# A change to a kernel

A Trainium2 kernel in raw Bass. Each change is traced through the code before it is run; then its result is given, and at the end why.

## The inputs

From the reference program:

~~~python
kernel_name = 'mk_dlrm_tower_d1_rec_r8_d11b2b'
~~~

The reference program's inputs, by name, type and shape:

~~~text
dense_ctx: float32 [512, 16]
ids: int32 [512, 32]
tbl_0: float32 [1000, 16]
tbl_1: float32 [1000, 16]
tbl_2: float32 [1250, 16]
tbl_3: float32 [125000, 16]
tbl_4: float32 [1000, 16]
tbl_5: float32 [125000, 16]
tbl_6: float32 [1250, 16]
tbl_7: float32 [125000, 16]
tbl_8: float32 [1000, 16]
tbl_9: float32 [125000, 16]
tbl_10: float32 [125000, 16]
tbl_11: float32 [125000, 16]
tbl_12: float32 [125000, 16]
tbl_13: float32 [12500, 16]
tbl_14: float32 [125000, 16]
tbl_15: float32 [1000, 16]
tbl_16: float32 [12500, 16]
tbl_17: float32 [1000, 16]
tbl_18: float32 [1000, 16]
tbl_19: float32 [1250, 16]
tbl_20: float32 [1000, 16]
tbl_21: float32 [1000, 16]
tbl_22: float32 [1250, 16]
tbl_23: float32 [1000, 16]
tbl_24: float32 [1250, 16]
tbl_25: float32 [1000, 16]
tbl_26: float32 [1250, 16]
tbl_27: float32 [12500, 16]
tbl_28: float32 [1000, 16]
tbl_29: float32 [12500, 16]
tbl_30: float32 [12500, 16]
tbl_31: float32 [12500, 16]
W_top1: float32 [208, 512]
b_top1: float32 [512]
W_top2: float32 [512, 256]
b_top2: float32 [256]
W_top3: float32 [256, 1]
L0_rec_W0: float32 [32, 32, 64]
L0_rec_W1: float32 [32, 64, 64]
L0_rec_W2: float32 [32, 64, 64]
~~~

## The kernel

This version passes the check below.

~~~python
from contextlib import ExitStack
import concourse.bass as bass
from concourse import mybir
F32 = mybir.dt.float32
I32 = mybir.dt.int32
ALU = mybir.AluOpType
ACT = mybir.ActivationFunctionType
AX = mybir.AxisListType
BATCH, FIELDS, DIM = 512, 32, 16
HID = 64
P = 128
TILES = BATCH // P
TCOLS = DIM * P
CH = 512
PC = 2 * CH
KT = FIELDS * HID // P
GR = 4
UNIT = 2
UPJ = KT // UNIT
L0U = 2
DENSE = 16
HOT = ((18, 20, 22, 24), (19, 21, 23, 25), (0, 2), (17, 26), (1,))
HP, HOT_C = 125, 10
HOT_TABLES = [t for group in HOT for t in group]
COLD = [t for t in range(FIELDS) if t not in HOT_TABLES]
def hot_place(t):
    return 2 * DIM * (t % 8 // 2), t // 8, t % 2
assert all(len({hot_place(t)[0] for t in group}) == len(group) for group in HOT)
TOP1, TOP2 = 512, 256
M1, M2 = TOP1 // P, TOP2 // P
X0ROWS = FIELDS + DIM
MADE = 2
TRANSPOSE_AT = 6
ZR = 4
PZR = 2
JOBS = ("L1a", "L0b", "L2a", "L1b", "L0c", "L2b")
POOL_UNITS = {"L1a": 2, "L2a": 2, "L1b": 2, "L2b": 2}
POOL_UNITS_LAST = {"L1a": 3, "L2a": 2, "L1b": 2, "L2b": 2}
POOL_AT = {0: (), 1: (5,), 2: (4, 7), 3: (3, 5, 7)}
FIRST = 16
BETWEEN = 3
GATHERS = {"L1a": range(FIRST, FIELDS), "L2a": range(0), "L1b": range(0, 10), "L2b": range(10, FIRST)}
GRANULES = {1: (0, 1, 2, 3), 2: (2, 3, 0, 1)}
def layer(job):
    return int(job[1])
class Counts:
    def __init__(self, last):
        self.last = last
        self.jobs = [j for j in JOBS if not (last and j == "L0c")]
        self.share = POOL_UNITS_LAST if last else POOL_UNITS
        self.dve, self.pool, self.mm, at, pat, mat = {}, {}, {}, 0, 0, 0
        self.dve_ends, self.pool_ends = [], []
        for j in self.jobs:
            self.dve[j], self.pool[j] = at, pat
            self.mm[j] = mat
            if layer(j) == 0:
                self.dve_ends += [mat + n + 1 for n in range(L0U)]
                mat += L0U + 1
            else:
                for pos in range(UPJ):
                    (self.pool_ends if pos in POOL_AT[self.share[j]] else self.dve_ends).append(mat + pos + 1)
                mat += UPJ
            at += L0U if layer(j) == 0 else UPJ - self.share[j]
            pat += self.share.get(j, 0)
        self.dve_units, self.pool_units, self.mm_units = at, pat, mat
    def pool_at(self, job):
        return POOL_AT[self.share[job]]
    def units(self, job):
        n = {True: 0, False: 0}
        for pos in range(UPJ):
            on_pool = pos in self.pool_at(job)
            yield pos, GRANULES[layer(job)][pos // 2], pos % 2, on_pool, n[on_pool]
            n[on_pool] += 1
    def job_number(self, job, i):
        return 6 * i + 2 + self.jobs.index(job)
    def dve_before(self, job, i):
        return L0U + i * BODY.dve_units + self.dve[job]
    def pool_before(self, job, i):
        return i * BODY.pool_units + self.pool[job]
    def used(self, job, i, granule):
        return self.mm_before(job, i) + 2 * GRANULES[layer(job)].index(granule) + 2
    def job_end(self, job, i):
        n = L0U if layer(job) == 0 else UPJ - self.share[job]
        return self.dve_before(job, i) + n, self.pool_before(job, i) + self.share.get(job, 0)
    def mm_before(self, job, i):
        return L0U + 1 + i * BODY.mm_units + self.mm[job]
    def mm_end(self, job, i):
        return self.mm_before(job, i) + (L0U + 1 if layer(job) == 0 else UPJ)
    def mm_when_free(self, job, n, on_pool, i):
        mine, before, ring = (self.pool_ends, BODY.pool_ends, PZR) if on_pool else (self.dve_ends, BODY.dve_ends, ZR)
        u = (self.pool if on_pool else self.dve)[job] + n - ring
        off = mine[u] if u >= 0 else max(before[u] - BODY.mm_units, -L0U)
        return L0U + 1 + i * BODY.mm_units + off
BODY, LAST = Counts(False), Counts(True)
assert BODY.dve_units % ZR == 0 and BODY.pool_units % PZR == 0
assert sorted(t for ts in GATHERS.values() for t in ts) == list(range(FIELDS))
def pair_of(job, i):
    return 2 * i + "abc".index(job[2])
def program(nc, dense_ctx, ids, tables, w_top1, b_top1, w_top2, b_top2, w_top3, w0, w1, w2, out):
    ctx = ExitStack()
    with ctx:
        def sb(name, shape, dt=F32):
            return ctx.enter_context(nc.sbuf_tensor(name, shape, dt))
        def sem(name):
            return ctx.enter_context(nc.semaphore(name))
        x0_dram = nc.dram_tensor("x0_dram", (TILES, X0ROWS, TCOLS), F32)
        w0_h2 = nc.dram_tensor("w0_h2", (FIELDS, 2 * FIELDS, HID), F32)
        w0_m2 = nc.dram_tensor("w0_m2", (X0ROWS, FIELDS, HID), F32)
        idx0 = sb("idx0", [P, FIELDS], I32)
        idx = sb("idx", [P, FIELDS], I32)
        emb = sb("emb", [P, FIELDS * DIM])
        dctx = sb("dctx", [P, DENSE])
        ident = sb("ident", [P, P])
        x0t = sb("x0t", [P, 4, P])
        rep = sb("rep", [P, PC])
        shf = sb("shf", [P, 4, PC])
        bc = sb("bc", [P, 6, GR, PC])
        z = sb("z", [P, ZR, UNIT, PC])
        pz = sb("pz", [P, PZR, UNIT, PC])
        z16 = sb("z16", [P, PC])
        xdup = sb("xdup", [P, 2, PC])
        xs = sb("xs", [P, 2, CH])
        zp = sb("zp", [P, 3, 2, P])
        zin = sb("zin", [P, 3, P])
        dense_t = sb("dense_t", [DENSE, P])
        h1 = sb("h1", [P, M1, P])
        h2 = sb("h2", [P, M2, P])
        yrow = sb("yrow", [1, P])
        w0s = sb("w0s", [P, 4, HID])
        w16s = sb("w16s", [P, HID])
        w0a = pz[:, 1, 0, 0:4 * HID].rearrange("p (t k) -> p t k", k=HID)
        w0b = pz[:, 1, 0, 4 * HID:8 * HID].rearrange("p (t k) -> p t k", k=HID)
        w16a = pz[0:DIM, 1, 0, 8 * HID:9 * HID]
        w16b = pz[0:DIM, 1, 0, 9 * HID:10 * HID]
        bc_flat = bc.rearrange("p s t c -> p (s t c)")
        used = 0
        def borrow(words):
            nonlocal used
            used += words
            assert used <= 6 * GR * PC
            return bc_flat[0:HP, used - words:used]
        ids_bc = borrow(P * FIELDS).bitcast(I32).rearrange("p (b t) -> p b t", t=FIELDS)
        row_no = borrow(2 * HOT_C).bitcast(I32).rearrange("p (k c) -> p k c", k=2)
        hot_c = {t: tables[t].shape[0] // HP for t in HOT_TABLES}
        assert all(tables[t].shape[0] == HP * c and c <= HOT_C for t, c in hot_c.items())
        hot_sizes = sorted(set(hot_c.values()))
        assert len(hot_sizes) <= 2
        hot_rows = {t: borrow(c * DIM).rearrange("p (c d) -> p c d", d=DIM) for t, c in hot_c.items()}
        odd_words = sum(c for t, c in hot_c.items() if t % 2) * 2 * DIM
        hot_odd = borrow(odd_words).rearrange("p (c d) -> p c d", d=2 * DIM)
        odd_at = {}
        for t in HOT_TABLES:
            if t % 2:
                odd_at[t] = sum(hot_c[u] for u in odd_at)
        onehot = {t: borrow(c * P).rearrange("p (c b) -> p c b", b=P) for t, c in hot_c.items()}
        used += GR * P
        assert used <= 6 * GR * PC
        pick = bc_flat[:, used - GR * P:used]
        wl = sb("wl", [P, 2, KT, HID])
        wt1 = sb("wt1", [P, 3, TOP1])
        wt1d = sb("wt1d", [DENSE, TOP1])
        wt2 = sb("wt2", [P, M1, TOP2])
        wt3 = sb("wt3", [P, M2])
        bt1 = sb("bt1", [P, M1])
        bt2 = sb("bt2", [P, M2])
        y_ps = ctx.enter_context(nc.psum_tensor("y_ps", [P, 2, CH], F32))
        x_ps = ctx.enter_context(nc.psum_tensor("x_ps", [P, 2, PC], F32))
        t_ps = ctx.enter_context(nc.psum_tensor("t_ps", [P, 4, P], F32))
        m_ps = ctx.enter_context(nc.psum_tensor("m_ps", [P, 4, P], F32))
        hot_ps = [m_ps[:, :, :], y_ps[:, 1, :].rearrange("p (q b) -> p q b", b=P)]
        ids_loaded = sem("ids_loaded")
        ids0_loaded = sem("ids0_loaded")
        ids1_loaded = sem("ids1_loaded")
        dctx_loaded = sem("dctx_loaded")
        ids_spread = sem("ids_spread")
        hot_loaded = [sem(f"hot_loaded{n}") for n in range(len(HOT))]
        hot_zeroed = sem("hot_zeroed")
        numbered = sem("numbered")
        onehot_made = sem("onehot_made")
        hot_mm = sem("hot_mm")
        hot_shifted = sem("hot_shifted")
        hot_summed = sem("hot_summed")
        gathered = sem("gathered")
        x0_transposed = sem("x0_transposed")
        x0t_ready = sem("x0t_ready")
        x0_stored = sem("x0_stored")
        l0_loaded = [sem(f"l0_loaded{n}") for n in range(L0U)]
        l0_first = [sem(f"l0_first{t}") for t in range(4)]
        rep_loaded = sem("rep_loaded")
        pick_ready = sem("pick_ready")
        repeated = sem("repeated")
        first_made = sem("first_made")
        bc_loaded = [sem(f"bc_loaded{n}") for n in range(6)]
        z_made = sem("z_made")
        z16_made = sem("z16_made")
        pz_made = sem("pz_made")
        x_ready = sem("x_ready")
        xdup_ready = sem("xdup_ready")
        xs_ready = sem("xs_ready")
        dsum_done = sem("dsum_done")
        zin_ready = sem("zin_ready")
        h1_mm = sem("h1_mm")
        h1_ready = sem("h1_ready")
        h2_mm = sem("h2_mm")
        h2_ready = sem("h2_ready")
        y_mm = sem("y_mm")
        contracted = sem("contracted")
        y_copied = sem("y_copied")
        y_stored = sem("y_stored")
        dense_transposed = sem("dense_transposed")
        dense_ready = sem("dense_ready")
        zeroed = sem("zeroed")
        ident_ready = sem("ident_ready")
        w0_copied = sem("w0_copied")
        w0_loaded = sem("w0_loaded")
        w0_summed = sem("w0_summed")
        w_loaded = sem("w_loaded")
        wt_loaded = sem("wt_loaded")
        def bc_slot(pair_parity, granule):
            return granule + (4 * pair_parity if granule < 2 else 0)
        def bc_count(job, i, granule):
            second = "abc".index(job[2])
            return 32 * (i + 1) if granule < 2 else 32 * (2 * i + second + 1)
        def parity(job):
            return "abc".index(job[2]) % 2
        made_inc = 32 // (2 * GR)
        zero_list = [zp[:], zin[:], z16[:], w16s[:]]
        block = ctx.enter_context(nc.Block())
        @block.sync
        def _(sp):
            def load_l0(base, loaded=[l0_loaded[t // UNIT] for t in range(4)], rep_loaded=l0_loaded[0]):
                sp.dma_start(rep[:, :], bass.AP(x0_dram, base, [[0, 4], [TCOLS, FIELDS], [1, PC]])).then_inc(rep_loaded, 16)
                for t in range(4):
                    if t == UNIT:
                        sp.dma_start(z16[0:DIM, :], bass.AP(x0_dram, base + DIM * TCOLS, [[TCOLS, DIM], [1, PC]])).then_inc(loaded[t], 16)
                    sp.dma_start(shf[:, t, :], bass.AP(x0_dram, base + 4 * t * TCOLS,
                                                       [[TCOLS, 4], [TCOLS, FIELDS], [1, PC]])).then_inc(loaded[t], 16)
            def load_bc(base, half, granule):
                slot = bc_slot(half, granule)
                for j in range(2):
                    sp.dma_start(bc[HID * j:HID * (j + 1), slot, :, :],
                                 bass.AP(x0_dram, base + j * TCOLS if j else base, [[0, HID], [2 * TCOLS, GR], [1, PC]])).then_inc(bc_loaded[slot], 16)
            def start(tile, half, granule=0):
                return tile * (X0ROWS * TCOLS) + (half * PC + 2 * GR * granule * TCOLS)
            sp.dma_start(idx0[:, :], ids[0:P, :]).then_inc(ids0_loaded, 16)
            sp.dma_start(ids_bc, bass.AP(ids.tensor, 0, [[0, HP], [FIELDS, P], [1, FIELDS]])).then_inc(ids_spread, 16)
            for n, group in enumerate(HOT):
                for t in group:
                    sp.dma_start(hot_rows[t], tables[t].rearrange("(p c) d -> p c d", p=HP)).then_inc(hot_loaded[n], 16)
            sp.dma_start(idx[:, :], ids[P:2 * P, :]).then_inc(ids1_loaded, 16)
            sp.dma_start(w0_h2[:, 0:FIELDS, :], w0).then_inc(w0_copied, 16)
            sp.dma_start(w0_h2[:, FIELDS:2 * FIELDS, :], w0).then_inc(w0_copied, 16)
            sp.dma_start(w0_m2[0:FIELDS, :, :], w0).then_inc(w0_copied, 16)
            sp.dma_start(w0_m2[FIELDS:X0ROWS, :, :], w0[0:DIM, :, :]).then_inc(w0_copied, 16)
            for n, w in enumerate((w1, w2)):
                for j in range(2):
                    sp.dma_start(wl[HID * j:HID * (j + 1), n, :, :],
                                 w.rearrange("(t j) h k -> j h t k", j=2)[j]).then_inc(w_loaded, 16)
            sp.wait_ge(w0_copied, 4 * 16)
            for j in range(4):
                rows = slice(FIELDS * j, FIELDS * (j + 1))
                sp.dma_start(w0a[rows, :, :], bass.AP(w0_h2, j * HID, [[(2 * FIELDS + 1) * HID, FIELDS], [4 * HID, 4], [1, HID]])).then_inc(w0_loaded, 16)
                sp.dma_start(w0b[rows, :, :], bass.AP(w0_m2, j * FIELDS * HID, [[(FIELDS + 1) * HID, FIELDS], [4 * FIELDS * HID, 4], [1, HID]])).then_inc(w0_loaded, 16)
            sp.dma_start(w16a, bass.AP(w0_h2, DIM * HID, [[(2 * FIELDS + 1) * HID, DIM], [1, HID]])).then_inc(w0_loaded, 16)
            sp.dma_start(w16b, bass.AP(w0_m2, DIM * FIELDS * HID, [[(FIELDS + 1) * HID, DIM], [1, HID]])).then_inc(w0_loaded, 16)
            for c in range(2):
                sp.dma_start(wt1[HID * c:HID * (c + 1), :, :], w_top1[0:3 * HID, :].rearrange("(l k) n -> k l n", l=3)).then_inc(wt_loaded, 16)
            sp.dma_start(wt1d[:, :], w_top1[3 * HID:3 * HID + DENSE, :]).then_inc(wt_loaded, 16)
            sp.dma_start(wt2[:, :, :], w_top2.rearrange("(t p) n -> p t n", p=P)).then_inc(wt_loaded, 16)
            with nc.allow_non_contiguous_dma(reason="a few hundred words, once"):
                sp.dma_start(wt3[:, :], w_top3.rearrange("(t p) o -> p (t o)", p=P)).then_inc(wt_loaded, 16)
                sp.dma_start(bt1[:, :], b_top1.rearrange("(t p) -> p t", p=P)).then_inc(wt_loaded, 16)
                sp.dma_start(bt2[:, :], b_top2.rearrange("(t p) -> p t", p=P)).then_inc(wt_loaded, 16)
            sp.wait_ge(x0_stored, 2 * 16)
            sp.wait_ge(zeroed, 1 + len(zero_list))
            load_l0(start(0, 0), l0_first, rep_loaded)
            for g in range(4):
                if g != MADE:
                    load_bc(start(0, 0, g), 0, g)
            sp.wait_ge(repeated, 2 * GR)
            def body(i, c):
                sp.wait_ge(contracted, c.mm_before("L1a", i))
                sp.dma_start(dctx[:, :], dense_ctx[bass.ds(i * P, P), :]).then_inc(dctx_loaded, 16)
                load_l0(start(i, 1))
                load_bc(start(i, 1, 0), 1, 0)
                load_bc(start(i, 1, 1), 1, 1)
                if not c.last:
                    sp.wait_ge(gathered, 16 * (len(COLD) + FIELDS * (i + 1)))
                    sp.dma_start(idx[:, :], ids[bass.ds((i + 2) % TILES * P, P), :]).then_inc(ids_loaded, 16)
                for g in (2, 3):
                    sp.wait_ge(contracted, c.used("L2a", i, g))
                    load_bc(start(i, 1, g), 1, g)
                if c.last:
                    return
                sp.wait_ge(x0_stored, 2 * 16 * (i + 2))
                load_l0(start(i + 1, 0))
                sp.wait_ge(contracted, c.mm_end("L2a", i))
                load_bc(start(i + 1, 0, 0), 0, 0)
                load_bc(start(i + 1, 0, 1), 0, 1)
                for g in (2, 3):
                    sp.wait_ge(contracted, c.used("L2b", i, g))
                    load_bc(start(i + 1, 0, g), 0, g)
            with sp.Fori(0, TILES - 1) as i:
                body(i, BODY)
            body(TILES - 1, LAST)
            sp.wait_ge(y_stored, 16 * (TILES + 1))
        @block.gpsimd
        def _(pool):
            pool.memset(ident[:, :], 0.0).then_inc(zeroed, 1)
            for t in zero_list:
                pool.memset(t, 0.0).then_inc(zeroed, 1)
            pool.memset(xs[:, 1, :], 0.0).then_inc(xs_ready, 1)
            pool.memset(dense_t[:, :], 0.0).then_inc(dense_ready, 1)
            pool.wait_ge(zeroed, 1)
            pool.affine_select(out=ident[:, :], in_=ident[:, :], compare_op=ALU.not_equal, fill=1.0,
                               base=0, pattern=[[-1, P]], channel_multiplier=1).then_inc(ident_ready, 1)
            for k, c in enumerate(hot_sizes):
                pool.iota(row_no[:, k, 0:c], pattern=[[1, c]], base=0, channel_multiplier=c).then_inc(numbered, 1)
            def gather(ts, idx=idx):
                for t in ts:
                    pool.indirect_dma_start(out=emb[:, DIM * t:DIM * (t + 1)], out_offset=None, in_=tables[t],
                                            in_offset=bass.IndirectOffsetOnAxis(ap=idx[:, t:t + 1], axis=0)).then_inc(gathered, 16)
            pool.wait_ge(hot_zeroed, 1)
            pool.wait_ge(ids0_loaded, 16)
            gather(COLD, idx0)
            pool.wait_ge(ids1_loaded, 16)
            pool.wait_ge(x0_transposed, 1)
            gather(range(FIRST))
            def body(i, c):
                for job in ("L1a", "L2a", "L1b", "L2b"):
                    src = layer(job) - 1
                    if c.share[job]:
                        pool.wait_ge(xdup_ready, 2 * pair_of(job, i) + src + 1)
                    for _, g, half, on_pool, n in c.units(job):
                        if not on_pool:
                            continue
                        slot = (c.pool[job] + n) % PZR
                        bslot = bc_slot(parity(job), g)
                        if n == 1 and not c.last:
                            if job == "L1b":
                                pool.wait_ge(ids_loaded, 16 * (i + 1))
                                pool.wait_ge(x0_transposed, i + 2)
                        pool.wait_ge(bc_loaded[bslot], bc_count(job, i, g))
                        pool.wait_ge(contracted, c.mm_when_free(job, n, True, i))
                        pool.tensor_tensor(out=pz[:, slot, :, :],
                                           in0=xdup[:, src, None, :].broadcast_to([P, UNIT, PC]),
                                           in1=bc[:, bslot, UNIT * half:UNIT * (half + 1), :], op=ALU.mult).then_inc(pz_made, 1)
                        if n == 0 and job == "L1a" and not c.last:
                            gather(GATHERS[job][:BETWEEN])
                    if c.last:
                        continue
                    if job[2] == "a":
                        gather(GATHERS[job][BETWEEN if job == "L1a" else 0:])
                    else:
                        with pool.If(i < TILES - 2):
                            gather(GATHERS[job])
            with pool.Fori(0, TILES - 1) as i:
                body(i, BODY)
            body(TILES - 1, LAST)
        @block.vector
        def _(dve):
            def l0_units(p, slot0, free):
                for n in range(L0U):
                    dve.wait_ge(l0_loaded[n], 3 * 16 * p)
                    dve.wait_ge(contracted, free[n])
                    dve.tensor_tensor(out=z[:, (slot0 + n) % ZR, :, :], in0=rep[:, None, :].broadcast_to([P, UNIT, PC]),
                                      in1=shf[:, UNIT * n:UNIT * (n + 1), :], op=ALU.mult).then_inc(z_made, 1)
                dve.tensor_tensor(out=z16[0:DIM, :], in0=rep[0:DIM, :], in1=z16[0:DIM, :], op=ALU.mult).then_inc(z16_made, 1)
            def dsum(number, par, lay, pr):
                dve.wait_ge(xs_ready, number + 1)
                dve.tensor_reduce(out=zp[:, lay, pr, :], in_=xs[:, par, :].rearrange("p (d b) -> p b d", b=P),
                                  op=ALU.add, axis=AX.X).then_inc(dsum_done, 1)
            def zadd(lay, number, mlps):
                dve.wait_ge(dsum_done, number + 1)
                if mlps is not None:
                    dve.wait_ge(h1_mm, mlps)
                dve.tensor_tensor(out=zin[:, lay, :], in0=zp[:, lay, 0, :], in1=zp[:, lay, 1, :], op=ALU.add).then_inc(zin_ready, 1)
            for area in (emb[:, :], hot_odd, hot_ps[0], hot_ps[1]):
                dve.memset(area, 0.0).then_inc(hot_zeroed, 1)
            dve.wait_ge(numbered, len(hot_sizes))
            dve.wait_ge(ids_spread, 16)
            for t in HOT_TABLES:
                k, c = hot_sizes.index(hot_c[t]), hot_c[t]
                dve.tensor_tensor(out=onehot[t], in0=ids_bc[:, None, :, t].broadcast_to([HP, c, P]),
                                  in1=row_no[:, k, 0:c, None].broadcast_to([HP, c, P]), op=ALU.is_equal).then_inc(onehot_made, 1)
            dve.wait_ge(zeroed, 1 + len(zero_list))
            dve.wait_ge(w0_loaded, 10 * 16)
            dve.tensor_copy(w0s[0:FIELDS, 0, :], w0a[0:FIELDS, 0, :]).then_inc(w0_summed, 1)
            dve.tensor_tensor(out=w0s[0:FIELDS, 1:4, :], in0=w0a[0:FIELDS, 1:4, :], in1=w0b[0:FIELDS, 1:4, :], op=ALU.add).then_inc(w0_summed, 1)
            for j in range(1, 4):
                rows = slice(FIELDS * j, FIELDS * (j + 1))
                dve.tensor_tensor(out=w0s[rows, :, :], in0=w0a[rows, :, :], in1=w0b[rows, :, :], op=ALU.add).then_inc(w0_summed, 1)
            dve.tensor_tensor(out=w16s[0:DIM, :], in0=w16a, in1=w16b, op=ALU.add).then_inc(w0_summed, 1)
            dve.wait_ge(ident_ready, 1)
            dve.memset(pick, 0.0).then_inc(pick_ready, 1)
            dve.wait_ge(pick_ready, 1)
            dve.tensor_copy(pick[0:FIELDS, :].rearrange("m (r n) -> m r n", n=HID),
                            ident[0:FIELDS, 2 * GR * MADE:2 * GR * (MADE + 1), None].broadcast_to([FIELDS, 2 * GR, HID])).then_inc(pick_ready, 1)
            dve.wait_ge(hot_mm, len(HOT))
            dve.tensor_copy(x0t[:, :, :], hot_ps[0]).then_inc(hot_summed, 1)
            dve.wait_ge(hot_summed, 1)
            dve.tensor_tensor(out=x0t[:, :, :], in0=x0t[:, :, :], in1=hot_ps[1], op=ALU.add).then_inc(hot_summed, 1)
            dve.wait_ge(hot_summed, 2)
            dve.wait_ge(x0_transposed, 1)
            dve.tensor_tensor(out=x0t[:, :, :], in0=x0t[:, :, :], in1=t_ps[:, :, :], op=ALU.add).then_inc(x0t_ready, 1)
            dve.wait_ge(rep_loaded, 16)
            for t in range(4):
                dve.wait_ge(l0_first[t], 16 * (2 if t == UNIT else 1))
                if t == UNIT:
                    dve.tensor_tensor(out=z16[0:DIM, :], in0=rep[0:DIM, :], in1=z16[0:DIM, :], op=ALU.mult).then_inc(z16_made, 1)
                dve.tensor_tensor(out=z[:, t // UNIT, t % UNIT, :], in0=rep[:, :], in1=shf[:, t, :],
                                  op=ALU.mult).then_inc(z_made if t % UNIT else first_made, 1)
            dsum(1, 0, 0, 0)
            def body(i, c):
                def units(job, hooks):
                    if layer(job) == 0:
                        l0_units(pair_of(job, i), L0U + c.dve[job], [c.mm_when_free(job, n, False, i) for n in range(L0U)])
                        return
                    src = layer(job) - 1
                    dve.wait_ge(x_ready, 2 * pair_of(job, i) + src + 1)
                    for _, g, half, on_pool, n in c.units(job):
                        if on_pool:
                            continue
                        if n in hooks:
                            hooks[n]()
                        bslot = bc_slot(parity(job), g)
                        dve.wait_ge(bc_loaded[bslot], bc_count(job, i, g))
                        dve.wait_ge(contracted, c.mm_when_free(job, n, False, i))
                        dve.tensor_tensor(out=z[:, (L0U + c.dve[job] + n) % ZR, :, :],
                                          in0=x_ps[:, src, None, :].broadcast_to([P, UNIT, PC]),
                                          in1=bc[:, bslot, UNIT * half:UNIT * (half + 1), :], op=ALU.mult).then_inc(z_made, 1)
                def sums(job, lay, pr, mlps=None):
                    def run():
                        number = c.job_number(job, i)
                        dsum(number, c.jobs.index(job) % 2, lay, pr)
                        if mlps is not None:
                            zadd(lay, number, mlps)
                    return run
                def sums_before():
                    dsum(6 * i + 1, 1, 2, 1)
                    zadd(2, 6 * i + 1, None)
                units("L1a", {3: sums_before})
                units("L0b", {})
                units("L2a", {2: sums("L1a", 1, 0), 5: sums("L0b", 0, 1, i + 1)})
                units("L1b", {3: sums("L2a", 2, 0)})
                if not c.last:
                    units("L0c", {})
                    units("L2b", {2: sums("L1b", 1, 1, i + 1), 5: sums("L0c", 0, 0)})
                else:
                    units("L2b", {3: sums("L1b", 1, 1, i + 1)})
                    sums("L2b", 2, 1, i + 1)()
            with dve.Fori(0, TILES - 1) as i:
                body(i, BODY)
            body(TILES - 1, LAST)
        @block.scalar
        def _(act):
            def spread(bank, src):
                for dst, done in ((x_ps, x_ready), (xdup, xdup_ready)):
                    for c in range(2):
                        for half in range(2):
                            op = act.activation(dst[HID * half:HID * (half + 1), src, CH * c:CH * (c + 1)],
                                                y_ps[HID * c:HID * (c + 1), bank, :], ACT.Relu)
                    op.then_inc(done, 1)
            def keep(bank, par):
                act.activation(xs[:, par, :], y_ps[:, bank, :], ACT.Relu).then_inc(xs_ready, 1)
            def copy_x0(tile):
                act.wait_ge(x0_transposed, tile + 1)
                act.activation(x0t[:, :, :], t_ps[:, :, :], ACT.Copy).then_inc(x0t_ready, 1)
            def store_x0(tile):
                act.wait_ge(x0t_ready, tile + 1)
                for row, quarters in ((0, 4), (FIELDS, 2)):
                    dst = bass.AP(x0_dram, tile * (X0ROWS * TCOLS) + row * TCOLS, [[P, P], [8 * TCOLS, quarters], [1, P]])
                    act.dma_start(dst, x0t[:, 0:quarters, :]).then_inc(x0_stored, 16)
            def evac(i, c, job):
                number = c.job_number(job, i)
                par = c.jobs.index(job) % 2
                act.wait_ge(contracted, c.mm_end(job, i))
                if layer(job) < 2:
                    spread(par, layer(job))
                act.wait_ge(dsum_done, number - 1)
                keep(par, par)
            def top1(n):
                act.wait_ge(h1_mm, n + 1)
                for m in range(M1):
                    op = act.activation(h1[:, m, :], m_ps[:, m, :], ACT.Relu, bias=bt1[:, m:m + 1])
                op.then_inc(h1_ready, 1)
            def top2(n):
                act.wait_ge(h2_mm, n + 1)
                for m in range(M2):
                    op = act.activation(h2[:, m, :], m_ps[:, m, :], ACT.Relu, bias=bt2[:, m:m + 1])
                op.then_inc(h2_ready, 1)
            def top3(n, block_row):
                act.wait_ge(y_mm, n + 1)
                act.activation(yrow[:, :], m_ps[0:1, 0, :], ACT.Copy).then_inc(y_copied, 1)
                act.wait_ge(y_copied, n + 1)
                act.dma_start(out[bass.ds(block_row * P, P), :].rearrange("b o -> o b"), yrow[:, :]).then_inc(y_stored, 16)
            act.wait_ge(hot_zeroed, 2)
            for n, group in enumerate(HOT):
                act.wait_ge(hot_loaded[n], 16 * len(group))
                for t in group:
                    if t % 2:
                        act.activation(hot_odd[:, odd_at[t]:odd_at[t] + hot_c[t], DIM:2 * DIM], hot_rows[t], ACT.Copy).then_inc(hot_shifted, 1)
            store_x0(0)
            act.wait_ge(zeroed, 1 + len(zero_list))
            act.wait_ge(wt_loaded, 7 * 16)
            def keep_repeat(h):
                act.wait_ge(repeated, h + 1)
                cols = slice(CH * (h % 2), CH * (h % 2 + 1))
                act.activation(bc[:, bc_slot(0, MADE), h // 2, cols], x_ps[:, 1, cols], ACT.Copy).then_inc(bc_loaded[bc_slot(0, MADE)], made_inc)
            for h in range(6):
                keep_repeat(h)
            act.wait_ge(contracted, L0U + 1)
            keep(0, 0)
            spread(0, 0)
            for h in (6, 7):
                keep_repeat(h)
            def body(i, c):
                evac(i, c, "L1a")
                top1(i)
                evac(i, c, "L0b")
                top2(i)
                if not c.last:
                    act.wait_ge(x0_stored, 2 * 16 * (i + 1))
                    copy_x0(i + 1)
                    store_x0(i + 1)
                evac(i, c, "L2a")
                top3(i, (i + TILES - 1) % TILES)
                act.wait_ge(dense_transposed, i + 1)
                act.wait_ge(h1_mm, i + 1)
                act.activation(dense_t[:, :], m_ps[0:DENSE, 1, :], ACT.Copy).then_inc(dense_ready, 1)
                evac(i, c, "L1b")
                if not c.last:
                    evac(i, c, "L0c")
                evac(i, c, "L2b")
                act.wait_ge(y_stored, 16 * (i + 1))
            with act.Fori(0, TILES - 1) as i:
                body(i, BODY)
            body(TILES - 1, LAST)
            top1(TILES)
            top2(TILES)
            top3(TILES, TILES - 1)
        @block.tensor
        def _(pe):
            def tile_mms(bank, weights, products, start, stop):
                for c in range(2):
                    op = pe.matmul(y_ps[HID * c:HID * (c + 1), bank, :], weights, products[:, CH * c:CH * (c + 1)],
                                   start=start, stop=stop)
                return op
            def keep_warm(n):
                for _ in range(n):
                    pe.matmul(x_ps[:, 0, 0:CH], ident[:, :], zp[:, 0:2, :, :], start=True, stop=True)
            def l0_job(first, p, slot0, bank):
                for n in range(L0U):
                    pe.wait_ge(z_made, first + n + 1)
                    for t in range(UNIT):
                        op = tile_mms(bank, w0s[:, UNIT * n + t, :], z[:, (slot0 + n) % ZR, t, :], n == 0 and t == 0, False)
                    op.then_inc(contracted, 1)
                pe.wait_ge(z16_made, p + 1)
                tile_mms(bank, w16s[:, :], z16[:, :], False, True).then_inc(contracted, 1)
            def transposes(tile):
                pe.wait_ge(gathered, 16 * (len(COLD) + FIELDS * tile))
                pe.wait_ge(x0t_ready, tile)
                for q in range(4):
                    op = pe.transpose(t_ps[:, q, :], emb[:, P * q:P * (q + 1)], ident[:, :])
                op.then_inc(x0_transposed, 1)
            pe.wait_ge(ident_ready, 1)
            pe.wait_ge(zeroed, 1 + len(zero_list))
            pe.wait_ge(hot_zeroed, 4)
            done = odd = 0
            for n, group in enumerate(HOT):
                done += len(group)
                odd += sum(t % 2 for t in group)
                pe.wait_ge(hot_loaded[n], 16 * len(group))
                if odd:
                    pe.wait_ge(hot_shifted, odd)
                pe.wait_ge(onehot_made, done)
                for c in range(HOT_C):
                    for t in group:
                        if c < hot_c[t]:
                            row, q, upper = hot_place(t)
                            rows = hot_odd[:, odd_at[t] + c, :] if upper else hot_rows[t][:, c, :]
                            width = 2 * DIM if upper else DIM
                            op = pe.matmul(hot_ps[upper][row:row + width, q, :], rows, onehot[t][:, c, :], start=c == 0, stop=c == hot_c[t] - 1)
                op.then_inc(hot_mm, 1)
            transposes(0)
            keep_warm(9)
            pe.wait_ge(w0_summed, 6)
            pe.wait_ge(w_loaded, 4 * 16)
            def repeat(h):
                if h >= 2:
                    pe.wait_ge(bc_loaded[bc_slot(0, MADE)], (h - 1) * made_inc)
                cols = slice(CH * (h % 2), CH * (h % 2 + 1))
                pe.matmul(x_ps[:, 1, cols], pick[:, P * (h // 2):P * (h // 2 + 1)], rep[:, cols], start=True, stop=True).then_inc(repeated, 1)
            def l0_first_tile(t):
                pe.wait_ge(z_made if t % UNIT else first_made, t // UNIT + 1)
                op = tile_mms(0, w0s[:, t, :], z[:, t // UNIT, t % UNIT, :], t == 0, t == 3)
                if t % UNIT:
                    op.then_inc(contracted, 1)
            pe.wait_ge(pick_ready, 2)
            pe.wait_ge(rep_loaded, 16)
            for h in range(3):
                repeat(h)
            l0_first_tile(0)
            repeat(3)
            repeat(4)
            l0_first_tile(1)
            repeat(5)
            pe.wait_ge(z16_made, 1)
            tile_mms(0, w16s[:, :], z16[:, :], False, False).then_inc(contracted, 1)
            l0_first_tile(2)
            l0_first_tile(3)
            repeat(6)
            repeat(7)
            pe.wait_ge(wt_loaded, 7 * 16)
            pe.wait_ge(xdup_ready, 1)
            def mlp1_begin(n):
                pe.wait_ge(zin_ready, 3 * n)
                pe.wait_ge(dense_ready, n + 1)
                for m in range(M1):
                    cols = slice(P * m, P * (m + 1))
                    pe.matmul(m_ps[:, m, :], wt1d[:, cols], dense_t[:, :], start=m == 0, stop=False, skip_group_check=True)
                    for lay in range(2):
                        pe.matmul(m_ps[:, m, :], wt1[:, lay, cols], zin[:, lay, :], start=False, stop=False, skip_group_check=True)
            def mlp1_end(n):
                pe.wait_ge(zin_ready, 3 * n + 1)
                for m in range(M1):
                    op = pe.matmul(m_ps[:, m, :], wt1[:, 2, P * m:P * (m + 1)], zin[:, 2, :], start=False, stop=True, skip_group_check=True)
                op.then_inc(h1_mm, 1)
            def mlp1(n):
                pe.wait_ge(zin_ready, 3 * n + 1)
                pe.wait_ge(dense_ready, n + 1)
                for m in range(M1):
                    cols = slice(P * m, P * (m + 1))
                    for lay in range(3):
                        pe.matmul(m_ps[:, m, :], wt1[:, lay, cols], zin[:, lay, :], start=lay == 0, stop=False)
                    op = pe.matmul(m_ps[:, m, :], wt1d[:, cols], dense_t[:, :], start=False, stop=True)
                op.then_inc(h1_mm, 1)
            def mlp2(n):
                pe.wait_ge(h1_ready, n + 1)
                for m in range(M2):
                    for t in range(M1):
                        op = pe.matmul(m_ps[:, m, :], wt2[:, t, P * m:P * (m + 1)], h1[:, t, :], start=t == 0, stop=t == M1 - 1)
                op.then_inc(h2_mm, 1)
            def mlp3(n):
                pe.wait_ge(h2_ready, n + 1)
                for t in range(M2):
                    op = pe.matmul(m_ps[0:1, 0, :], wt3[:, t:t + 1], h2[:, t, :], start=t == 0, stop=t == M2 - 1)
                op.then_inc(y_mm, 1)
            def dense(i):
                pe.wait_ge(dctx_loaded, 16 * (i + 1))
                pe.wait_ge(y_copied, i + 1)
                pe.transpose(m_ps[0:DENSE, 1, :], dctx[:, :], ident[:, :]).then_inc(dense_transposed, 1)
            def body(i, c):
                def job(name, middle=None, at=4):
                    number = c.job_number(name, i)
                    bank = c.jobs.index(name) % 2
                    pe.wait_ge(xs_ready, number - 1)
                    if layer(name) == 0:
                        l0_job(c.dve_before(name, i), pair_of(name, i), L0U + c.dve[name], bank)
                        return
                    for pos, g, half, on_pool, n in c.units(name):
                        if pos == at and middle:
                            middle()
                        if on_pool:
                            pe.wait_ge(pz_made, c.pool_before(name, i) + n + 1)
                            src = pz[:, (c.pool[name] + n) % PZR, :, :]
                        else:
                            pe.wait_ge(z_made, c.dve_before(name, i) + n + 1)
                            src = z[:, (L0U + c.dve[name] + n) % ZR, :, :]
                        for t in range(UNIT):
                            op = tile_mms(bank, wl[:, layer(name) - 1, GR * g + UNIT * half + t, :], src[:, t, :],
                                          pos == 0 and t == 0, pos == UPJ - 1 and t == UNIT - 1)
                        op.then_inc(contracted, 1)
                job("L1a")
                mlp1(i)
                job("L0b")
                mlp2(i)
                job("L2a", middle=None if c.last else lambda: transposes(i + 1), at=TRANSPOSE_AT)
                mlp3(i)
                job("L1b", middle=lambda: dense(i))
                if not c.last:
                    job("L0c")
                job("L2b", middle=(lambda: mlp1_begin(TILES)) if c.last else None, at=UPJ - 1)
            with pe.Fori(0, TILES - 1) as i:
                body(i, BODY)
            body(TILES - 1, LAST)
            mlp1_end(TILES)
            mlp2(TILES)
            mlp3(TILES)
def kernel(**inputs):
    import numpy as np
    import concourse.bacc as bacc
    from concourse.bass_utils import run_bass_kernel_spmd
    nc = bacc.Bacc("TRN2", target_bir_lowering=False, num_devices=1, dynamic_dma_scratch_size=8192)
    arrays, args = {}, {}
    for name, value in inputs.items():
        a = np.ascontiguousarray(value)
        arrays[f"in_{name}"] = a
        args[name] = nc.dram_tensor(f"in_{name}", a.shape, mybir.dt.from_np(a.dtype), kind="ExternalInput").ap()
    out = nc.dram_tensor("out_0", (BATCH, 1), F32, kind="ExternalOutput").ap()
    program(nc, args["dense_ctx"], args["ids"], [args[f"tbl_{t}"] for t in range(FIELDS)],
            args["W_top1"], args["b_top1"], args["W_top2"], args["b_top2"], args["W_top3"],
            args["L0_rec_W0"], args["L0_rec_W1"], args["L0_rec_W2"], out)
    return run_bass_kernel_spmd(nc, [arrays], core_ids=[0]).results[0]["out_0"]
~~~

## The check

Each version is built for the chip and then run in the instruction-level simulator with its race detector on. The run must end, and the outputs must be finite and agree with the reference within bounds. A version can fail by a data race, a semaphore race, a deadlock, NaN or inf, wrong values, a read of memory that it has not written, or a refusal by the build. The simulator fills memory that was never written with NaN and refuses most reads of bytes that still belong to an earlier tile.

## Change 1, to the kernel above

~~~diff
--- before.py
+++ after.py
@@ -1,4 +1,4 @@
-from contextlib import ExitStack
+from contextlib import ExitStack, nullcontext
 import concourse.bass as bass
 from concourse import mybir
 F32 = mybir.dt.float32
@@ -44,8 +44,8 @@
 def layer(job):
     return int(job[1])
 class Counts:
-    def __init__(self, last):
-        self.last = last
+    def __init__(self, first=False, last=False):
+        self.first, self.last = first, last
         self.jobs = [j for j in JOBS if not (last and j == "L0c")]
         self.share = POOL_UNITS_LAST if last else POOL_UNITS
         self.dve, self.pool, self.mm, at, pat, mat = {}, {}, {}, 0, 0, 0
@@ -72,7 +72,7 @@
             yield pos, GRANULES[layer(job)][pos // 2], pos % 2, on_pool, n[on_pool]
             n[on_pool] += 1
     def job_number(self, job, i):
-        return 6 * i + 2 + self.jobs.index(job)
+        return len(JOBS) * i + 1 + self.jobs.index(job)
     def dve_before(self, job, i):
         return L0U + i * BODY.dve_units + self.dve[job]
     def pool_before(self, job, i):
@@ -91,7 +91,7 @@
         u = (self.pool if on_pool else self.dve)[job] + n - ring
         off = mine[u] if u >= 0 else max(before[u] - BODY.mm_units, -L0U)
         return L0U + 1 + i * BODY.mm_units + off
-BODY, LAST = Counts(False), Counts(True)
+BODY, FIRST_BODY, LAST = Counts(), Counts(first=True), Counts(last=True)
 assert BODY.dve_units % ZR == 0 and BODY.pool_units % PZR == 0
 assert sorted(t for ts in GATHERS.values() for t in ts) == list(range(FIELDS))
 def pair_of(job, i):
@@ -300,17 +300,16 @@
                 for g in (2, 3):
                     sp.wait_ge(contracted, c.used("L2b", i, g))
                     load_bc(start(i + 1, 0, g), 0, g)
-            with sp.Fori(0, TILES - 1) as i:
+            body(0, FIRST_BODY)
+            with sp.Fori(1, TILES - 1) as i:
                 body(i, BODY)
             body(TILES - 1, LAST)
-            sp.wait_ge(y_stored, 16 * (TILES + 1))
+            sp.wait_ge(y_stored, 16 * TILES)
         @block.gpsimd
         def _(pool):
             pool.memset(ident[:, :], 0.0).then_inc(zeroed, 1)
             for t in zero_list:
                 pool.memset(t, 0.0).then_inc(zeroed, 1)
-            pool.memset(xs[:, 1, :], 0.0).then_inc(xs_ready, 1)
-            pool.memset(dense_t[:, :], 0.0).then_inc(dense_ready, 1)
             pool.wait_ge(zeroed, 1)
             pool.affine_select(out=ident[:, :], in_=ident[:, :], compare_op=ALU.not_equal, fill=1.0,
                                base=0, pattern=[[-1, P]], channel_multiplier=1).then_inc(ident_ready, 1)
@@ -352,9 +351,10 @@
                     if job[2] == "a":
                         gather(GATHERS[job][BETWEEN if job == "L1a" else 0:])
                     else:
-                        with pool.If(i < TILES - 2):
+                        with nullcontext() if c.first else pool.If(i < TILES - 2):
                             gather(GATHERS[job])
-            with pool.Fori(0, TILES - 1) as i:
+            body(0, FIRST_BODY)
+            with pool.Fori(1, TILES - 1) as i:
                 body(i, BODY)
             body(TILES - 1, LAST)
         @block.vector
@@ -429,27 +429,28 @@
                         dve.tensor_tensor(out=z[:, (L0U + c.dve[job] + n) % ZR, :, :],
                                           in0=x_ps[:, src, None, :].broadcast_to([P, UNIT, PC]),
                                           in1=bc[:, bslot, UNIT * half:UNIT * (half + 1), :], op=ALU.mult).then_inc(z_made, 1)
-                def sums(job, lay, pr, mlps=None):
+                def sums(job, lay, pr, add=False):
                     def run():
                         number = c.job_number(job, i)
                         dsum(number, c.jobs.index(job) % 2, lay, pr)
-                        if mlps is not None:
-                            zadd(lay, number, mlps)
+                        if add:
+                            zadd(lay, number, None if c.first else i)
                     return run
                 def sums_before():
-                    dsum(6 * i + 1, 1, 2, 1)
-                    zadd(2, 6 * i + 1, None)
-                units("L1a", {3: sums_before})
+                    dsum(len(JOBS) * i, 1, 2, 1)
+                    zadd(2, len(JOBS) * i, None)
+                units("L1a", {} if c.first else {3: sums_before})
                 units("L0b", {})
-                units("L2a", {2: sums("L1a", 1, 0), 5: sums("L0b", 0, 1, i + 1)})
+                units("L2a", {2: sums("L1a", 1, 0), 5: sums("L0b", 0, 1, add=True)})
                 units("L1b", {3: sums("L2a", 2, 0)})
                 if not c.last:
                     units("L0c", {})
-                    units("L2b", {2: sums("L1b", 1, 1, i + 1), 5: sums("L0c", 0, 0)})
+                    units("L2b", {2: sums("L1b", 1, 1, add=True), 5: sums("L0c", 0, 0)})
                 else:
-                    units("L2b", {3: sums("L1b", 1, 1, i + 1)})
-                    sums("L2b", 2, 1, i + 1)()
-            with dve.Fori(0, TILES - 1) as i:
+                    units("L2b", {3: sums("L1b", 1, 1, add=True)})
+                    sums("L2b", 2, 1, add=True)()
+            body(0, FIRST_BODY)
+            with dve.Fori(1, TILES - 1) as i:
                 body(i, BODY)
             body(TILES - 1, LAST)
         @block.scalar
@@ -477,22 +478,22 @@
                 act.wait_ge(contracted, c.mm_end(job, i))
                 if layer(job) < 2:
                     spread(par, layer(job))
-                act.wait_ge(dsum_done, number - 1)
+                act.wait_ge(dsum_done, max(number - 1, 1) if c.first else number - 1)
                 keep(par, par)
             def top1(n):
-                act.wait_ge(h1_mm, n + 1)
+                act.wait_ge(h1_mm, n)
                 for m in range(M1):
                     op = act.activation(h1[:, m, :], m_ps[:, m, :], ACT.Relu, bias=bt1[:, m:m + 1])
                 op.then_inc(h1_ready, 1)
             def top2(n):
-                act.wait_ge(h2_mm, n + 1)
+                act.wait_ge(h2_mm, n)
                 for m in range(M2):
                     op = act.activation(h2[:, m, :], m_ps[:, m, :], ACT.Relu, bias=bt2[:, m:m + 1])
                 op.then_inc(h2_ready, 1)
             def top3(n, block_row):
-                act.wait_ge(y_mm, n + 1)
+                act.wait_ge(y_mm, n)
                 act.activation(yrow[:, :], m_ps[0:1, 0, :], ACT.Copy).then_inc(y_copied, 1)
-                act.wait_ge(y_copied, n + 1)
+                act.wait_ge(y_copied, n)
                 act.dma_start(out[bass.ds(block_row * P, P), :].rearrange("b o -> o b"), yrow[:, :]).then_inc(y_stored, 16)
             act.wait_ge(hot_zeroed, 2)
             for n, group in enumerate(HOT):
@@ -516,24 +517,30 @@
                 keep_repeat(h)
             def body(i, c):
                 evac(i, c, "L1a")
-                top1(i)
+                if not c.first:
+                    top1(i)
                 evac(i, c, "L0b")
-                top2(i)
+                if not c.first:
+                    top2(i)
                 if not c.last:
                     act.wait_ge(x0_stored, 2 * 16 * (i + 1))
                     copy_x0(i + 1)
                     store_x0(i + 1)
                 evac(i, c, "L2a")
-                top3(i, (i + TILES - 1) % TILES)
+                if not c.first:
+                    top3(i, i - 1)
                 act.wait_ge(dense_transposed, i + 1)
-                act.wait_ge(h1_mm, i + 1)
+                if not c.first:
+                    act.wait_ge(h1_mm, i)
                 act.activation(dense_t[:, :], m_ps[0:DENSE, 1, :], ACT.Copy).then_inc(dense_ready, 1)
                 evac(i, c, "L1b")
                 if not c.last:
                     evac(i, c, "L0c")
                 evac(i, c, "L2b")
-                act.wait_ge(y_stored, 16 * (i + 1))
-            with act.Fori(0, TILES - 1) as i:
+                if not c.first:
+                    act.wait_ge(y_stored, 16 * i)
+            body(0, FIRST_BODY)
+            with act.Fori(1, TILES - 1) as i:
                 body(i, BODY)
             body(TILES - 1, LAST)
             top1(TILES)
@@ -614,21 +621,21 @@
             pe.wait_ge(wt_loaded, 7 * 16)
             pe.wait_ge(xdup_ready, 1)
             def mlp1_begin(n):
-                pe.wait_ge(zin_ready, 3 * n)
-                pe.wait_ge(dense_ready, n + 1)
+                pe.wait_ge(zin_ready, 3 * n - 1)
+                pe.wait_ge(dense_ready, n)
                 for m in range(M1):
                     cols = slice(P * m, P * (m + 1))
                     pe.matmul(m_ps[:, m, :], wt1d[:, cols], dense_t[:, :], start=m == 0, stop=False, skip_group_check=True)
                     for lay in range(2):
                         pe.matmul(m_ps[:, m, :], wt1[:, lay, cols], zin[:, lay, :], start=False, stop=False, skip_group_check=True)
             def mlp1_end(n):
-                pe.wait_ge(zin_ready, 3 * n + 1)
+                pe.wait_ge(zin_ready, 3 * n)
                 for m in range(M1):
                     op = pe.matmul(m_ps[:, m, :], wt1[:, 2, P * m:P * (m + 1)], zin[:, 2, :], start=False, stop=True, skip_group_check=True)
                 op.then_inc(h1_mm, 1)
             def mlp1(n):
-                pe.wait_ge(zin_ready, 3 * n + 1)
-                pe.wait_ge(dense_ready, n + 1)
+                pe.wait_ge(zin_ready, 3 * n)
+                pe.wait_ge(dense_ready, n)
                 for m in range(M1):
                     cols = slice(P * m, P * (m + 1))
                     for lay in range(3):
@@ -636,25 +643,27 @@
                     op = pe.matmul(m_ps[:, m, :], wt1d[:, cols], dense_t[:, :], start=False, stop=True)
                 op.then_inc(h1_mm, 1)
             def mlp2(n):
-                pe.wait_ge(h1_ready, n + 1)
+                pe.wait_ge(h1_ready, n)
                 for m in range(M2):
                     for t in range(M1):
                         op = pe.matmul(m_ps[:, m, :], wt2[:, t, P * m:P * (m + 1)], h1[:, t, :], start=t == 0, stop=t == M1 - 1)
                 op.then_inc(h2_mm, 1)
             def mlp3(n):
-                pe.wait_ge(h2_ready, n + 1)
+                pe.wait_ge(h2_ready, n)
                 for t in range(M2):
                     op = pe.matmul(m_ps[0:1, 0, :], wt3[:, t:t + 1], h2[:, t, :], start=t == 0, stop=t == M2 - 1)
                 op.then_inc(y_mm, 1)
-            def dense(i):
+            def dense(i, c):
                 pe.wait_ge(dctx_loaded, 16 * (i + 1))
-                pe.wait_ge(y_copied, i + 1)
+                if not c.first:
+                    pe.wait_ge(y_copied, i)
                 pe.transpose(m_ps[0:DENSE, 1, :], dctx[:, :], ident[:, :]).then_inc(dense_transposed, 1)
             def body(i, c):
                 def job(name, middle=None, at=4):
                     number = c.job_number(name, i)
                     bank = c.jobs.index(name) % 2
-                    pe.wait_ge(xs_ready, number - 1)
+                    if not (c.first and name == "L1a"):
+                        pe.wait_ge(xs_ready, number - 1)
                     if layer(name) == 0:
                         l0_job(c.dve_before(name, i), pair_of(name, i), L0U + c.dve[name], bank)
                         return
@@ -672,16 +681,20 @@
                                           pos == 0 and t == 0, pos == UPJ - 1 and t == UNIT - 1)
                         op.then_inc(contracted, 1)
                 job("L1a")
-                mlp1(i)
+                if not c.first:
+                    mlp1(i)
                 job("L0b")
-                mlp2(i)
+                if not c.first:
+                    mlp2(i)
                 job("L2a", middle=None if c.last else lambda: transposes(i + 1), at=TRANSPOSE_AT)
-                mlp3(i)
-                job("L1b", middle=lambda: dense(i))
+                if not c.first:
+                    mlp3(i)
+                job("L1b", middle=lambda: dense(i, c))
                 if not c.last:
                     job("L0c")
                 job("L2b", middle=(lambda: mlp1_begin(TILES)) if c.last else None, at=UPJ - 1)
-            with pe.Fori(0, TILES - 1) as i:
+            body(0, FIRST_BODY)
+            with pe.Fori(1, TILES - 1) as i:
                 body(i, BODY)
             body(TILES - 1, LAST)
             mlp1_end(TILES)
~~~

### Trace

Step 1, the hunks in order.
- Import: `nullcontext` added.
- `Counts.__init__`: a `first` flag. `job_number` becomes `len(JOBS) * i + 1 + index`, one lower than before. `FIRST_BODY` added.
- sync: tile 0 peeled, loop `Fori(1, TILES - 1)`, final `y_stored` wait lowered to `16 * TILES`.
- gpsimd: memsets of `xs[:, 1, :]` (inc `xs_ready`) and of `dense_t` (inc `dense_ready`) removed. Tile 0 peeled, with `nullcontext()` in place of `pool.If`.
- vector body: `sums` takes `add`; `sums_before` uses `len(JOBS) * i` and is skipped for the first tile; tile 0 peeled.
- scalar: `dsum_done` wait gets `max(number - 1, 1)` for the first tile; `top1/2/3` wait for `n`; these, a `h1_mm` wait and a `y_stored` wait are skipped on the first tile; `top3(i, i - 1)`.
- tensor: MLP waits lowered by one; `mlp1..3`, the `y_copied` wait and the first `xs_ready` wait are skipped on the first tile; tile 0 peeled.

Step 2, build-time names. TILES = 512 / 128 = 4, so the loop covers i = 1, 2 and `LAST` takes 3. `body(TILES - 1, LAST)` already used a plain int i, and `body(0, FIRST_BODY)` does likewise: `bass.ds((0 + 2) % 4 * P, P)` is rows 256 to 383. `max(number - 1, 1) if c.first` is evaluated on ints only, as `c.first` implies i = 0. `Counts()` refers to `BODY` only inside methods called later. `FIRST_BODY.jobs` has all six entries and the same shares as `BODY`. Nothing here stops the build.

Step 3, MLP counts. Does dropping MLP 0 shift every counter consistently? `h1_mm` is first raised by `mlp1(1)`, and `top1(1)` waits for 1. `h1_ready`, `h2_mm`, `h2_ready`, `y_mm` and `y_copied` follow the same pattern. `dense_ready` had one memset increment and one per `dense`; now it is 1 after tile 0, and `mlp1(1)` asks `dense_ready >= 1`. The memset is not needed for data, because `act.activation(dense_t[:, :], ...)` writes it first. `y_stored` gets top3 at i = 1, 2, 3 and `top3(TILES)`: four DMAs, 64 = `16 * TILES`. These close.

Step 4, `zin_ready`. Tile 0 has adds at L0b (lay 0) and L1b (lay 1), giving 2; tile 1 `sums_before` gives 3. `mlp1(1)` waits `3 * 1` = 3. At the tail `mlp1_begin(4)` waits 11: 2 + 3 + 3 + 3 (sums_before, L0b, L1b of tile 3) = 11, and `mlp1_end` waits 12, raised by L2b. These agree.

Step 5, the numbering of `xs_ready`. Who raises it now? The only remaining increments are in `keep`. `keep(0, 0)` in the scalar prologue gives 1. `evac(0, c, "L1a")` gives 2, `evac` of L0b gives 3, and so on. Job numbers at i = 0: L1a 1, L0b 2, L2a 3, L1b 4, L0c 5, L2b 6. `dsum` waits `xs_ready, number + 1`: for L1a 2, which its own keep supplies; for L2b of tile 0, number 6 = `len(JOBS) * 1`, waiting for 7. The body is consistent, with the prologue's layer-0 job as number 0.

Step 6, the prologue's own sum. Which number does it carry? Between the gpsimd hunk, which ends at `@block.vector`, and the vector hunk beginning inside `units`, no line changes (the hunk offsets stay equal: `-429` and `+429`). So the vector prologue still ends with `dsum(1, 0, 0, 0)`, and `dsum` still opens with `dve.wait_ge(xs_ready, number + 1)`, that is `xs_ready >= 2`. Formerly the removed memset and `keep(0, 0)` together made 2. Now `keep(0, 0)` makes 1.

Step 7, can the second increment arrive while the vector queue stands at that wait? It must come from `keep` in `evac(0, c, "L1a")`. That starts with `act.wait_ge(contracted, c.mm_end(job, i))`: `mm_before` = 2 + 1 = 3, plus UPJ 8 = 11. The tensor prologue raises `contracted` to 3 (t = 1, z16, t = 3). The other 8 belong to L1a. At position 0, `POOL_AT[2]` is (4, 7), so this is a vector unit: `pe.wait_ge(z_made, c.dve_before(name, i) + n + 1)` = 2 + 0 + 0 + 1 = 3. The vector prologue has raised `z_made` to 2 (t = 1 and t = 3); the others went to `first_made`. The third increment is in `units("L1a", ...)`, which the vector engine issues after `dsum(1, 0, 0, 0)`.

So the cycle is: vector waits for `xs_ready` 2, scalar waits for `contracted` 11, tensor waits for `z_made` 3, vector raises that only past its wait. ScalarE and VectorE run strict FIFO queues and TensorE's matmuls keep program order by the Trainium skill's TensorE page, and a wait sits in each engine's own stream. Nothing outside breaks it: gpsimd raises no `xs_ready` any more.

Step 8, does the scalar `dsum_done >= 1` matter? It is also raised by the stuck `dsum`, but the `contracted` wait is ahead of it in `evac`, so it is a second consequence.

Step 9, does anything fail before the stop? The prologue sum's input `xs[:, 0, :]` is written by `keep(0, 0)`. Gpsimd goes on: its L1a units wait `xdup_ready >= 1`, `bc_loaded` and `contracted` as before, then it gathers fields 16 to 31 into `emb`; it already waited `x0_transposed >= 1`, after the transposes read `emb`. It then stops at L2a's `xdup_ready >= 2`. Sync passes `contracted >= 3`, starts loading tile 0's second half under the unchanged waits and then parks at a later `contracted` or `gathered` wait. The removed memsets only wrote `xs[:, 1, :]` and `dense_t`, neither read by then. No new access pair appears before the stall.

Step 10, weighing. The renumbering is coherent everywhere except the one unchanged call, whose wait value is one too high. The stall is on every schedule and in the first tile, before any output is stored. The forecast is that the run stops with all engines waiting: a deadlock.

Verdict before the run: it deadlocks (chance of passing: 2 in 100).

### Result

The version deadlocked.

~~~text
DeadlockException: Deadlock detected!
simulate(): machine quiescent with 53 timeline(s) still parked — deadlock:
  core 0 I-124: parked on SemWait { wait: SyncWait { sync_type: semaphore, id: 149, ant_name: Some("contracted"), wait_mode: sem_ge_imm, wait_value: Some(16), wait_reg: None }, receive_overhead_ns: 0 }
  core 0 I-1321: parked on SemWait { wait: SyncWait { sync_type: semaphore, id: 149, ant_name: Some("contracted"), wait_mode: sem_ge_imm, wait_value: Some(11), wait_reg: None }, receive_overhead_ns: 8 }
[cut]
~~~

## Trying a fix

Steps 6 and 7 found this fault. The message's `contracted` 11 is scalar's `evac` of tile 0's L1a; 16 matches sync's `used("L2a", 0, 2)`; the remaining timelines are cut. The prologue call must carry the new number 0, so that `keep(0, 0)` alone satisfies it.

~~~diff
--- before.py
+++ after.py
@@ -411,5 +411,5 @@
                 dve.tensor_tensor(out=z[:, t // UNIT, t % UNIT, :], in0=rep[:, :], in1=shf[:, t, :],
                                   op=ALU.mult).then_inc(z_made if t % UNIT else first_made, 1)
-            dsum(1, 0, 0, 0)
+            dsum(0, 0, 0, 0)
             def body(i, c):
                 def units(job, hooks):
~~~

The call now waits for `xs_ready` 1, raised only by `keep(0, 0)`, so vector reaches L1a and raises `z_made` to 3. Later sums need no change: job n waits for n + 1, `dsum_done` reaches 2 after L1a, and the last L2b, number 23, needs 24 keeps: 1 + 18 + 5. The stall may have hidden a fault in the peeled tile or a bare loop index as a wait value, but the recounted waits agree. Chance of passing: 92 in 100.

The patched version passed the check.

The run confirms the new literal: the whole program, peeled first tile included, ends with values in bounds and no race reported; the patched version was not run on a chip. The patch cures the fault: it lowers one wait to the count that is left, adds no order, and gives up neither an overlap nor a part of the change. The printed code shows no second place to mend.

## Why change 1 failed

A wait can be met only by increments that do not themselves stand behind it. The rule comes from the code, where each engine's own stream holds its waits. Before the change, `pool.memset(xs[:, 1, :], 0.0).then_inc(xs_ready, 1)` supplied the other increment, and it waited for nothing on the vector engine. A chip would hang too (not run).

The trace in hindsight. Steps 6 and 7 decided it, and their counts hold. The result settles the point that step 9 left open between "a later `contracted` or `gathered` wait": a `contracted` wait fits sync, which must then have passed its `gathered` wait, as the pool's L1a gathers ran. The renumbering that steps 3 to 5 found consistent is borne out by the patched version, which leaves it as it was.

To carry over. When a change removes a dummy increment and renumbers the waits on that semaphore, recount every caller, including prologue calls outside the diff that pass the number as a literal.
